# A change to a kernel

A Trainium2 kernel in raw Bass. Each change is traced through the code before it is run; then its result is given, and at the end why.

## The inputs

From the reference program:

~~~python
kernel_name = 'mk_perceiver_d1_seqx_r2_0635d6'
~~~

The reference program's inputs, by name, type and shape:

~~~text
x: float32 [32, 32, 1024]
ctx_512: float32 [32, 257, 256]
L0_xattn_Wq: float32 [1024, 1024]
L0_xattn_Wkv_expand: float32 [2048, 256]
L0_xattn_Wout: float32 [1024, 1024]
L0_attn_nu_log: float32 [128]
L0_attn_theta_log: float32 [128]
L0_attn_B_re: float32 [128, 1024]
L0_attn_B_im: float32 [128, 1024]
L0_attn_C_re: float32 [1024, 128]
L0_attn_C_im: float32 [1024, 128]
L0_attn_D: float32 [1024]
L0_ffn_in_gamma: float32 [1024]
L0_ffn_in_beta: float32 [1024]
L0_ffn_agg_w: float32 [1024, 1024]
L0_ffn_agg_b: float32 [1024]
L0_ffn_pn_gamma: float32 [1024]
L0_ffn_pn_beta: float32 [1024]
L0_ffn_d1_w: float32 [1024, 4096]
L0_ffn_d1_b: float32 [4096]
L0_ffn_d2_w: float32 [4096, 1024]
L0_ffn_d2_b: float32 [1024]
L0_ffn_bc_w: float32 [1024, 1024]
L0_ffn_bc_b: float32 [1024]
L0_ffn_gate_w: float32 [1024, 1024]
L0_ffn_gate_b: float32 [1024]
L0_ffn_out_gamma: float32 [1024]
L0_ffn_out_beta: float32 [1024]
~~~

## The kernel

This version passes the check below. Parts that the changes do not touch are left out, as marked.

~~~python
from contextlib import ExitStack
import concourse.bass as bass
from concourse import mybir
F32 = mybir.dt.float32
I32 = mybir.dt.int32
ALU = mybir.AluOpType
ACT = mybir.ActivationFunctionType
AX = mybir.AxisListType
P = 128
BANK = 512
TWO_PI = 6.283185307179586
MASKED = -1.0e38
LN_EPS = 1e-5
FFN_EPS = 1e-6
class Count:
    def __init__(self, sem):
        self.sem, self.n, self.term = sem, 0, 0
    def one(self, instruction, by=1):
        instruction.then_inc(self.sem, by)
        self.n += by
        return self.term + self.n
    def enter(self, turn, per_turn):
        self.start, self.per_turn, self.term = self.n, per_turn, turn * per_turn
    def leave(self, turns):
        assert self.n - self.start == self.per_turn, (self.n - self.start, self.per_turn)
        self.n, self.term = self.start + turns * self.per_turn, 0
def build(nc, x, xT, ctxT_d, wkT_d, wvT_d, wqT_d, woT_d, bT_d, cT_d, nu_log, theta_log, Dskip,
          in_gamma, in_beta, agg_w, agg_b, pn_gamma, pn_beta, d1_w, d1_b, d2_w, d2_b,
          bc_w, bc_b, gate_w, gate_b, out_gamma, out_beta, out):
    NB, SQ, D = x.shape
    L = 256
    HEADS = 16
    HD = D // HEADS
    KD, KL = D // P, L // P
    BT = P // SQ
    G = NB // BT
    TG = G // 2
    NST = nu_log.shape[0]
    HID = 4 * D
    NJ = 4
    W4 = D // NJ
    H4 = HID // NJ
    STEPS = 4
    assert SQ == 32 and P == NST and L == 2 * P and W4 == 256 and H4 == 2 * BANK and TG * P == BANK
    x_t = x.rearrange("b s d -> (b s) d").rearrange("(g p) d -> g p d", p=P)
    out_t = out.rearrange("b s d -> (b s) d").rearrange("(g p) d -> g p d", p=P)
    with ExitStack() as ctx:
        mem = ctx.enter_context(nc.sbuf_tensor("mem", [P, 53200], F32))
        ps = ctx.enter_context(nc.psum_tensor("ps", [P, 8 * BANK], F32))
        top = [0]
        def take(cols, at=None):
            lo = top[0] if at is None else at
            if at is None:
                top[0] += cols
            assert lo + cols <= 53200, lo + cols
            return mem[:, lo:lo + cols]
        def shaped(ap, **dims):
            return ap.rearrange("p (" + " ".join(dims) + ") -> p " + " ".join(dims), **dims)
        SLOT = 2 * D
        R_WQ = 0
        R_WKV = KD * D
        R_O = R_WKV + KL * 2 * D
        R_WO = R_O + G * D
        R_BC = R_WO + KD * D
        R_T = R_BC + 4 * D
# ... lines 66 to 78 left out
        R_U = R_T + 8 * D
# ... lines 80 to 83 left out
        QUAD, TOK = KD // 2, 2 * P
# ... lines 85 to 91 left out
        x_sum = [[shaped(take(D, R_U + (4 + i) * D), k=QUAD, t=TOK) for i in range(3)],
                 [xcT[0][:, lo, early], xcT[0][:, lo, late], xcT[0][:, hi, early]]]
        x_in = take(D, R_U)
        xd = take(D, R_U + D)
        x2 = take(D, R_U + 2 * D)
        xd_last = take(D, R_U + 3 * D)
        x1 = take(D, R_U + 4 * D)
        x1n = take(D, R_U + 5 * D)
        x1nT = shaped(take(D, R_U + 6 * D), k=KD, t=P)
        top[0] = R_U + 7 * D
        R_STATE = top[0]
        state = [shaped(take(2 * BT * 48), c=2, b=BT, t=48) for _ in range(2)]
        stmp = shaped(take(2 * P), c=2, b=BT, t=SQ)
        R_H = top[0]
        hT = shaped(take(2 * P), c=2, b=BT, t=SQ)
        R_SKIP = top[0]
# ... lines 108 to 134 left out
        R_SPENT = top[0]
# ... lines 136 to 139 left out
        R_EARLY = top[0]
# ... lines 141 to 160 left out
        RING, RES = len(ring), len(resident) + 1
        assert R_STATE + 2 * 2 * BT * 48 + 2 * P == R_U + 8 * D
        LATE = 9
        D1P = 2 * KD
        D2P = HID // P // 2
        PIECES = D1P + D2P
# ... lines 167 to 187 left out
        x2_d = nc.dram_tensor("x2_spill", [G, P, D], F32, kind="Internal").ap()
        gate_d = nc.dram_tensor("gate_spill", [G, P, D], F32, kind="Internal").ap()
        def bank(i, cols=BANK):
            return ps[:, i * BANK:i * BANK + cols]
        TA, TB = bank(0), bank(1)
        def sem(name):
            return ctx.enter_context(nc.semaphore(name))
# ... lines 195 to 219 left out
        probs_zero = sem("probs_zero")
        x_loaded = sem("x_loaded")
        dskip_loaded = sem("dskip_loaded")
        a_full, a_free = sem("a_full"), sem("a_free")
# ... lines 224 to 230 left out
        pT_ready = sem("pT_ready")
        y_full, y_read = sem("y_full"), sem("y_read")
        x1n_ready = sem("x1n_ready")
        xd_ready = sem("xd_ready")
# ... lines 235 to 268 left out
        block = ctx.enter_context(nc.Block())
        K0, V0, K1, V1, PROJ = 0, KD, 2 * KD, 3 * KD, 4 * KD
        NP = KD // 2
        P1, P6, P7, P5, P2, P4, P3 = range(1, 8)
        U2, U3, C22, U4, C11, C21, C12 = range(1, 8)
        Q_END = 7 * 2 * NP
        def q_bank(p, product):
            return bank((1, 2, 3, 0)[(7 * p + product - P1) % 4], TOK)
        def score_bank(t, e):
            if t < TG:
                return bank(4 + 2 * (t // 2) + e)[:, t % 2 * TOK:(t % 2 + 1) * TOK]
            return bank((4 if t == TG + 1 else 6) + e, TOK)
        RESIDENT_Q = [2, 4, 5, 8, 9, 12, 14, 16, 18, 20, 22, 24, 27, 30]
        PARTED_Q = RESIDENT_Q[-1]
        BC_AT = [11, 25, 28, 31]
        STREAMED_Q = [q for q in range(PIECES) if q not in RESIDENT_Q]
        AGG = KD // 2
        OLD = G - 2
        FIRST = [8, 42, 66, 90, 123]
        GAPS = [(2, 0, 1)] + [(2, 2, 1)] * (STEPS - 1)
        HID_A, HID_B = 11, 18
        def gates_after(step, q):
            first = FIRST[step] + sum(GAPS[step])
            return first + (q + 1) * (FIRST[step + 1] - first) // PIECES
        def half_done(step, q):
            u = gates_after(step, q)
            return divmod(u // KD - 1, 2) if u % KD == 0 and u != gates_after(step, q - 1) else None
        def used_to(step, q):
            assert q in STREAMED_Q
            return AGG + step * len(STREAMED_Q) + STREAMED_Q.index(q) + 1
        def piece_source(q):
            return d1_w[q] if q < D1P else d2_w[q - D1P]
        def as_piece(slot, q):
            return shaped(slot, j=NJ, n=BANK) if q < D1P else shaped(slot, j=2, n=D)
        @block.sync
        def _(sp):
            sp.dma_start(ctxT[0], ctxT_d[0]).then_inc(ctx_in[0], 16)
            sp.dma_start(x_all[:, 0:TG, :], x_t[0:TG].rearrange("g p d -> p g d")).then_inc(xs_in[0], 16)
            sp.dma_start(wvT, wvT_d).then_inc(wv_in, 16)
            sp.dma_start(xcT[0], xT[0]).then_inc(xT_in[0], 16)
            for q in range(2):
                sp.dma_start(wqT[:, q], wqT_d[q]).then_inc(wq_in[q], 16)
            sp.dma_start(x_all[:, TG:G, :], x_t[TG:G].rearrange("g p d -> p g d")).then_inc(xs_in[1], 16)
            for q in range(2, 4):
                sp.dma_start(wqT[:, q], wqT_d[q]).then_inc(wq_in[q], 16)
            sp.dma_start(xcT[1], xT[1]).then_inc(xT_in[1], 16)
            sp.dma_start(ctxT[1], ctxT_d[1]).then_inc(ctx_in[1], 16)
            for name, w in (("in_g", in_gamma), ("in_b", in_beta), ("agg_b", agg_b), ("pn_g", pn_gamma),
                            ("pn_b", pn_beta), ("d2_b", d2_b)):
                for j in range(NJ):
                    sp.dma_start(packed[name][32 * j:32 * j + 32, :],
                                 w[None, j * W4:(j + 1) * W4].broadcast_to([32, W4])).then_inc(par_loaded, 16)
            sp.wait_ge(q_full, Q_END)
            sp.dma_start(woT, woT_d).then_inc(wo_in, 16)
            sp.dma_start(bT, bT_d).then_inc(b_in, 16)
            sp.wait_ge(q_read, Q_END)
            sp.dma_start(dskip, Dskip[None, :].broadcast_to([P, D])).then_inc(dskip_loaded, 16)
            sp.wait_ge(proj_full, PROJ)
            sp.dma_start(cT, cT_d).then_inc(c_in, 16)
            def load_resident(r, signal):
                sp.dma_start(as_piece(resident[r], RESIDENT_Q[r]), piece_source(RESIDENT_Q[r])).then_inc(signal, 16)
            sp.wait_ge(s_full, G)
            sp.dma_start(x_in, x_t[0, :, :]).then_inc(x_loaded, 16)
            sp.dma_start(gate_bias, gate_b[None, :].broadcast_to([P, D])).then_inc(gbias_loaded, 16)
            sp.dma_start(shaped(ring[0], j=2, n=D), agg_w[0]).then_inc(slot_in[0], 16)
            def store_x2(g):
                sp.wait_ge(c_read, 2 * g + 3)
                sp.dma_start(x2_d[g, :, :], x2).then_inc(x2_stored, 16)
            def next_x(g):
                sp.wait_ge(y_read, 2 * g)
                sp.dma_start(x_in, x_t[g, :, :]).then_inc(x_loaded, 16)
            next_x(1)
            sp.wait_ge(o_full, 2 * G)
            for m in range(1, AGG):
                sp.dma_start(shaped(ring[m], j=2, n=D), agg_w[m]).then_inc(slot_in[m], 16)
            sp.dma_start(gw, gate_w).then_inc(gw_loaded, 16)
            load_resident(0, res_wkv)
            for i in range(1, G // 2):
                next_x(2 * i)
                store_x2(2 * i - 2)
                next_x(2 * i + 1)
                store_x2(2 * i - 1)
                sp.wait_ge(y_full, 4 * i)
                load_resident(i, res_o)
            sp.wait_ge(y_full, 2 * G)
            load_resident(4, res_o)
            for r in range(5, LATE):
                load_resident(r, res_wo)
            store_x2(G - 2)
            sp.wait_ge(xd_ready, G)
            for j in range(NJ):
                sp.dma_start(d1_bias[32 * j:32 * j + 32, :],
                             d1_b[None, j * H4:(j + 1) * H4].broadcast_to([32, H4])).then_inc(dbias_loaded, 16)
            sp.wait_ge(bu_full, G)
            load_resident(9, res_one[9])
            def load_parted():
                sp.wait_ge(st_in, 2)
                flat = piece_source(PARTED_Q).rearrange("p j n -> p (j n)")
                for i, part in enumerate(parted):
                    sp.dma_start(part, flat[:, parted_at[i]:parted_at[i + 1]]).then_inc(res_one[RES - 1], 16)
            def load_bc(n):
                sp.dma_start(shaped(bc_slot[n], j=2, n=D), bc_w[n]).then_inc(bc_in[n], 16)
# ... lines 371 to 399 left out
            def bring_back(t):
                if t < G - 1:
                    sp.wait_ge(gate_stored, 16 * (2 * t + 3))
                    sp.dma_start(gate_back[:, t, :], gate_d[t, :, :]).then_inc(gate_in[t], 16)
                sp.dma_start(x_back[:, t, :], x2_d[t, :, :]).then_inc(x2_in[t], 16)
# ... lines 405 to 421 left out
        def _(pool):
            chain = Count(pool_chain)
            def then(instruction):
                pool.wait_ge(pool_chain, chain.one(instruction))
            def ones_where_zero(ap, base, pattern, fill=1.0):
                return nc.gpsimd.affine_select(out=ap, in_=ap, compare_op=ALU.not_equal, fill=fill, base=base,
                                               pattern=pattern, channel_multiplier=1)
            then(nc.gpsimd.memset(ident, 0.0))
# ... lines 430 to 442 left out
            def power_of(dst, src, exponent):
                return nc.gpsimd.tensor_tensor(dst, src, exponent, ALU.pow)
            for g in range(2):
                tiles = slice(g * TG, (g + 1) * TG)
# ... lines 447 to 459 left out
            def residual(g, xd=xd):
                pool.wait_ge(var_ready, g + 1)
                power_of(rstd, veps, power).then_inc(rstd_ready, 1)
                if xd is not xd_last and g:
                    pool.wait_ge(c_read, 2 * g + 1)
                if g == 0:
                    pool.wait_ge(dskip_loaded, 16)
                pool.wait_ge(x1n_ready, g + 1)
                nc.gpsimd.tensor_tensor(xd, x1n, dskip, ALU.mult).then_inc(xd_half, 1)
                pool.wait_ge(xd_half, g + 1)
                nc.gpsimd.tensor_tensor(xd, xd, x1, ALU.add).then_inc(xd_ready, 1)
            pool.wait_ge(s_full, G)
            then(nc.gpsimd.memset(h_last, 0.0))
# ... lines 473 to 481 left out
            power_of(zscale[:, 0:OLD], vz[:, 0:OLD], powers8[:, 0:OLD]).then_inc(zr_ready, 1)
            residual(G - 1, xd_last)
            def deviation(n):
                pool.wait_ge(var_ready, n)
                power_of(rstd, veps, power).then_inc(rstd_ready, 1)
# ... lines 487 to 507 left out
        def _(act):
            A = Count(a_free)
            def copy(dst, src):
                return nc.scalar.activation(dst, src, ACT.Copy)
            def bank_a(dst, src=None):
                act.wait_ge(a_full, A.term + A.n + 1)
                A.one(copy(dst, shaped(TA, k=4, n=P) if src is None else src))
            for h in range(4):
                act.dma_start(wkT[:, h], wkT_d[h]).then_inc(wk_in[h], 16)
            act.dma_start(ssm[:, 0:1], nu_log[:, None]).then_inc(ssm_in, 16)
            act.dma_start(ssm[:, 1:2], theta_log[:, None]).then_inc(ssm_in, 16)
            def projected(p, dst):
                act.wait_ge(proj_full, p + 1)
                copy(dst, bank(p % 3)).then_inc(proj_evac, 1)
            def keys(p):
                if p == K1:
                    act.wait_ge(s_full, TG)
                projected(p, kT[:, p % KD, :])
            def values(p):
                if p == V1:
                    act.wait_ge(o_full, 2 * TG)
                t, n = divmod(p % KD, 2)
                projected(p, v[:, t, n * BANK:(n + 1) * BANK])
            def first_product(p):
                act.wait_ge(q_full, 7 * p + P1)
                if p:
                    act.wait_ge(q_read, 7 * (p - 1) + C11)
                copy(q_first, q_bank(p, P1)).then_inc(first_copied, 1)
            def exponentials(t):
                act.wait_ge(shifted_ready, t + 1)
                if t % TG == 0:
                    act.wait_ge(rs_ready, t // TG + 1)
                nc.scalar.activation(soft[(t + 1) % 3], soft[(t + 1) % 3], ACT.Exp, scale=rs8[:, t:t + 1]).then_inc(exp_ready, 1)
            def attended(t):
                for n in range(2):
                    act.wait_ge(o_full, 2 * t + n + 1)
                    copy(oT[:, t, :, 64 * n:64 * n + 64], shaped(bank(4 + n), k=KD, t=64)).then_inc(o_evac, 1)
# ... lines 545 to 588 left out
            def bu(g):
                act.wait_ge(bu_full, g + 1)
                for c in range(2):
                    last = nc.scalar.activation(state[0][:, c, :, 16:16 + SQ],
                                                shaped(bank(6)[:, c * P:(c + 1) * P], b=BT, t=SQ),
                                                ACT.Copy, scale=gam)
                last.then_inc(bu_evac, 1)
# ... lines 596 to 598 left out
            for g in range(G - 1):
                bank_a(x1nT[:, 0:4, :])
                bu(g)
            last = x2_d.rearrange("g (b s) d -> (g b) s d", s=SQ)
# ... lines 603 to 607 left out
            def z_load(t, turned):
                act.wait_ge(b_full, turned)
                act.dma_start(zst, x2_d[t, :, :]).then_inc(zx_loaded, 16)
            def z_norm(t):
                act.wait_ge(zx_loaded, 16 * t + 16)
                act.wait_ge(zshift_ready, 1 if t < OLD else 2)
                nc.scalar.activation(zst, zst, ACT.Identity, scale=zscale[:, t:t + 1], bias=zshift[:, t:t + 1])\
                    .then_inc(z_ready, 1)
            def tanh(tile, sums):
                act.wait_ge(g_read, sums + 2)
                nc.scalar.activation(tile, tile, ACT.Tanh, scale=0.5).then_inc(tanh_ready, 1)
            def store_gate(t, n):
                tanh(gate_out, 2 * t + n + 1)
                act.wait_ge(tanh_ready, 2 * t + n + 1)
                act.dma_start(gate_d[t, :, n * BANK:(n + 1) * BANK], gate_out).then_inc(gate_stored, 16)
            def half_gate(step, q):
                t, n = half_done(step, q)
                if n == 0:
                    if t + 1 < G:
                        z_norm(t + 1)
                        store_gate(t, 0)
                    return
                if t + 1 < G:
                    bank_a(zT[:, 0:4, :])
                if t + 2 < G:
                    z_load(t + 2, G + t + 2 + step + (1 if q >= HID_B else 0))
                store_gate(t, 1)
            def gelu(step, i):
                act.wait_ge(hsum_ready, 2 * step + i + 1)
                part = hid[:, i * BANK:(i + 1) * BANK]
                nc.scalar.activation(part, part, ACT.Gelu).then_inc(hid_ready, 1)
            def thought():
                bank_a(tT, shaped(TA[:, 0:2 * P], c=2, m=P))
            act.wait_ge(y_read, 2 * G)
            act.dma_start(zst, x2_d[0, :, :]).then_inc(zx_loaded, 16)
            bank_a(x1nT[:, 0:4, :])
            z_norm(0)
            bu(G - 1)
            act.wait_ge(c_read, 2 * G - 1)
            bank_a(zT[:, 0:4, :])
            act.wait_ge(b_full, G + 1)
            copy(zT[:, 4:8, :], shaped(TB, k=4, n=P)).then_inc(b_free, 1)
            z_load(1, G + 1)
            thought()
            z_norm(1)
            for step in range(STEPS):
                thought()
                if step == 0:
                    store_gate(0, 0)
                for q in range(PIECES):
                    if q == KD:
                        gelu(step, 0)
                    if q == HID_A:
                        bank_a(hidT[:, 0:4, :])
                    if q == 2 * KD:
                        gelu(step, 1)
                    if half_done(step, q):
                        half_gate(step, q)
            thought()
            tanh(gate_back[:, G - 1, :], 2 * G)
            act.wait_ge(tail_in, 32)
            nc.scalar.activation(t_gamma, t_gamma, ACT.Copy, scale=float(D) ** 0.5).then_inc(gamma_ready, 1)
            for t in range(G):
                act.wait_ge(nm_ready, t + 1)
# ... lines 672 to 678 left out
        def _(dve):
            chain = Count(dve_chain)
            B = Count(b_free)
            def then(instruction):
                dve.wait_ge(dve_chain, chain.one(instruction))
            def bank_b(dst, src=None):
                dve.wait_ge(b_full, B.term + B.n + 1)
                B.one(nc.vector.tensor_copy(dst, shaped(TB, k=4, n=P) if src is None else src))
            def settled():
                dve.sem_inc(passed_dve, 1)
            def norm(dst, src, n):
                dve.wait_ge(rstd_ready, n + 1)
                return nc.vector.tensor_scalar(dst, src, mv[:, 0:1], rstd, ALU.subtract, ALU.mult)
            col = [ssm[:, i:i + 1] for i in range(20)]
            ts, tt, stt = nc.vector.tensor_scalar, nc.vector.tensor_tensor, nc.vector.scalar_tensor_tensor
# ... lines 694 to 725 left out
            def last_weights():
                nc.vector.memset(last_weight[:, 0, SQ - 1:SQ], 1.0)
                then(nc.vector.memset(last_weight[:, 1, SQ - 1:SQ], 0.0))
                for l in range(5):
                    s = 2 ** l
                    near, far = slice(SQ - s, SQ), slice(SQ - 2 * s, SQ - s)
                    a, b, nb = (apow[:, l, i:i + 1] for i in range(3))
                    re, im = last_weight[:, 0], last_weight[:, 1]
                    then(ts(last_weight[:, :, far], last_weight[:, :, near], a, None, ALU.mult))
                    chain.one(stt(re[:, far], im[:, near], nb, re[:, far], ALU.mult, ALU.add))
                    then(stt(im[:, far], re[:, near], b, im[:, far], ALU.mult, ALU.add))
            def tile_stats(t):
                if t % TG == 0:
                    dve.wait_ge(xs_in[t // TG], 16)
                for i in range(2):
                    ins = nc.vector.bn_stats(s6[:, i, :], x_all[:, t, i * BANK:(i + 1) * BANK])
                    chain.one(ins) if i == 0 else then(ins)
                settled()
                then(nc.vector.bn_aggr(mv8[:, t, :], s6))
            def mean_diagonals(g):
                tiles = slice(g * TG, (g + 1) * TG)
                ts(veps8[:, tiles], mv8[:, tiles, 1], LN_EPS, float(HD), ALU.add, ALU.mult).then_inc(v8_ready, 1)
                if g:
                    dve.wait_ge(mean_full, g)
                for t in range(TG):
                    last = ts(diag[:, t, :], ident, mv8[:, g * TG + t, 0:1], None, ALU.mult)
                last.then_inc(mean_diag, 1)
            def centre(g, ks):
                dve.wait_ge(mean_full, g + 1)
                dve.wait_ge(xT_in[g], 16)
                for k in ks:
                    tt(xcT[g][:, k, :], xcT[g][:, k, :], bank((3, 6)[g]), ALU.subtract).then_inc(xc_ready, 1)
            def wq_s12(p):
                w, (s1, s2, s4) = wqT[:, p], wq_sum[p]
                dve.wait_ge(wq_in[p], 16)
                tt(s1, w[:, lo, P:2 * P], w[:, hi, P:2 * P], ALU.add).then_inc(wq_sums, 1)
                dve.wait_ge(wq_sums, 4 * p + 1)
                tt(s2, s1, w[:, lo, 0:P], ALU.subtract).then_inc(wq_sums, 1)
            def wq_s34(p):
                w, (s1, s2, s4) = wqT[:, p], wq_sum[p]
                tt(w[:, lo, P:2 * P], w[:, lo, 0:P], w[:, lo, P:2 * P], ALU.subtract).then_inc(wq_sums, 1)
                dve.wait_ge(wq_sums, 4 * p + 2)
                tt(s4, w[:, hi, 0:P], s2, ALU.subtract).then_inc(wq_sums, 1)
            def x_t1(g):
                dve.wait_ge(xc_ready, KD * (g + 1))
                if g:
                    dve.wait_ge(q_full, 7 * (NP - 1) + P1)
                tt(x_sum[g][0], xcT[g][:, lo, late], xcT[g][:, lo, early], ALU.subtract).then_inc(x_sums, 1)
            def x_t2(g):
                dve.wait_ge(x_sums, 4 * g + 1)
                if g:
                    dve.wait_ge(q_full, 7 * (NP - 1) + P7)
                tt(x_sum[g][1], xcT[g][:, hi, late], x_sum[g][0], ALU.subtract).then_inc(x_sums, 1)
            def x_t3(g):
                tt(xcT[g][:, lo, late], xcT[g][:, hi, late], xcT[g][:, lo, late], ALU.subtract).then_inc(x_sums, 1)
            def x_t4(g):
                dve.wait_ge(x_sums, 4 * g + 2)
                if g:
                    dve.wait_ge(q_full, 7 * (NP - 1) + P2)
                tt(x_sum[g][2], xcT[g][:, hi, early], x_sum[g][1], ALU.subtract).then_inc(x_sums, 1)
            def u2(p):
                dve.wait_ge(first_copied, p + 1)
                dve.wait_ge(q_full, 7 * p + P6)
                if p:
                    dve.wait_ge(q_read, 7 * p)
                tt(q_u2, q_first, q_bank(p, P6), ALU.add).then_inc(q_read, 1)
            def u3(p):
                dve.wait_ge(q_full, 7 * p + P7)
                dve.wait_ge(q_read, 7 * p + U2)
                tt(q_u3, q_u2, q_bank(p, P7), ALU.add).then_inc(q_read, 1)
            def quarter22(p):
                dve.wait_ge(q_full, 7 * p + P5)
                dve.wait_ge(q_read, 7 * p + U3)
                tt(qT[:, NP + p % NP, late], q_u3, q_bank(p, P5), ALU.add).then_inc(q_read, 1)
            def u4(p):
                tt(q_u2, q_u2, q_bank(p, P5), ALU.add).then_inc(q_read, 1)
            def quarter11(p):
                dve.wait_ge(q_full, 7 * p + P2)
                tt(qT[:, p % NP, early], q_first, q_bank(p, P2), ALU.add).then_inc(q_read, 1)
            def quarter21(p):
                dve.wait_ge(q_full, 7 * p + P4)
                tt(qT[:, NP + p % NP, early], q_u3, q_bank(p, P4), ALU.add).then_inc(q_read, 1)
            def quarter12(p):
                dve.wait_ge(q_full, 7 * p + P3)
                dve.wait_ge(q_read, 7 * p + U4)
                tt(qT[:, p % NP, late], q_u2, q_bank(p, P3), ALU.add).then_inc(q_read, 1)
            def shifted(t):
                dve.wait_ge(s_full, t + 2 - t % 2 if t < TG else t + 1)
                sc = soft[(t + 1) % 3]
                if t >= 3:
                    dve.wait_ge(pT_ready, t - 2)
                mask = causal[:, None, :].broadcast_to([P, HEADS // 2, SQ])
                for e in range(2):
                    ins = tt(sc[:, e::2, :], shaped(score_bank(t, e), h=HEADS // 2, k=SQ), mask, ALU.add)
                    chain.one(ins) if e == 0 else ins.then_inc(s_read, 1)
                dve.wait_ge(s_read, t + 1)
                then(nc.vector.reduce_max(mx, sc, axis=AX.X))
                tt(sc, sc, mx[:, :, None].broadcast_to([P, HEADS, SQ]), ALU.subtract)\
                    .then_inc(shifted_ready, 1)
            def weights(t):
                sc = soft[(t + 1) % 3]
                dve.wait_ge(exp_ready, t + 1)
                then(nc.vector.reduce_sum(rs, sc, axis=AX.X))
                then(nc.vector.reciprocal(ri, rs))
                then(tt(sc, sc, ri[:, :, None].broadcast_to([P, HEADS, SQ]), ALU.mult))
            def turned_weights(t):
                sc = soft[(t + 1) % 3]
                if t == 0:
                    dve.wait_ge(probs_zero, 1)
                if t:
                    dve.wait_ge(o_full, 2 * t)
                for j in range(BT):
                    r = slice(32 * j, 32 * j + 32)
                    last = nc.vector.transpose(probsT[r, :, 32 * j:32 * j + SQ], sc[r].rearrange("p h k -> p (h k)"))
                last.then_inc(pT_ready, 1)
# ... lines 841 to 918 left out
            quarter21(5)
            quarter12(5)
            shifted(3)
            weights(2)
            u2(6)
            u3(6)
            turned_weights(2)
            quarter22(6)
            u4(6)
            quarter11(6)
            quarter21(6)
            weights(3)
            quarter12(6)
            turned_weights(3)
            u2(7)
            u3(7)
            quarter22(7)
            u4(7)
            quarter11(7)
            quarter21(7)
            quarter12(7)
            powers()
            last_weights()
            def residual(g, n):
                h = slice(n * BANK, (n + 1) * BANK)
                if n == 0:
                    dve.wait_ge(x_loaded, 16 * g + 16)
                if g == 0:
                    dve.wait_ge(pT_ready, G - 2 + n)
                dve.wait_ge(y_full, 2 * g + n + 1)
                tt(x1[:, h], x_in[:, h], bank(2 + n), ALU.add).then_inc(y_read, 1)
                dve.wait_ge(y_read, 2 * g + n + 1)
                settled()
                ins = nc.vector.bn_stats(s6[:, n, :], x1[:, h])
                if n == 0:
                    chain.one(ins)
                    return
                then(ins)
                settled()
                then(nc.vector.bn_aggr(mv, s6))
                nc.vector.tensor_scalar_add(veps, mv[:, 1:2], LN_EPS).then_inc(var_ready, 1)
                if g:
                    norm(x1n, x1, g).then_inc(x1n_ready, 1)
            def level(l):
                s, src, dst = 2 ** l, state[l % 2], state[(l + 1) % 2]
                a, b, nb = (apow[:, l, i:i + 1] for i in range(3))
                now, old = slice(16, 16 + SQ), slice(16 - s, 16 - s + SQ)
                to = dst[:, :, :, now] if l < 4 else hT
                then(stt(stmp.rearrange("p c b t -> p (c b) t"),
                         src.rearrange("p c b t -> p (c b) t")[:, :, old], a,
                         src.rearrange("p c b t -> p (c b) t")[:, :, now], ALU.mult, ALU.add))
                chain.one(stt(to[:, 0], src[:, 1, :, old], nb, stmp[:, 0], ALU.mult, ALU.add))
                ins = stt(to[:, 1], src[:, 0, :, old], b, stmp[:, 1], ALU.mult, ALU.add)
                then(ins) if l < 4 else ins.then_inc(h_ready, 1)
            def recurrence(g):
                dve.wait_ge(bu_evac, g + 2)
                for l in range(5):
                    level(l)
            def last_state():
                dve.wait_ge(bu_evac, G + 1)
                u = state[0].rearrange("p c b t -> p (c b) t")[:, :, 16:16 + SQ]
                shape = [P, 2, 2 * BT, SQ]
                then(tt(last_product, u[:, None, :, :].broadcast_to(shape),
                        last_weight[:, :, None, :].broadcast_to(shape), ALU.mult))
                then(nc.vector.reduce_sum(last_sum.rearrange("p w c b -> p (w c b)"),
                                          last_product.rearrange("p w m t -> p (w m) t"), axis=AX.X))
                new = slice(NB - BT, NB)
                tt(h_last[:, 0, new], last_sum[:, 0, 0], last_sum[:, 1, 1], ALU.subtract).then_inc(hl_ready, 1)
                tt(h_last[:, 1, new], last_sum[:, 0, 1], last_sum[:, 1, 0], ALU.add).then_inc(hl_ready, 1)
            def add_half(g, n, xd, at):
                h = slice(n * BANK, (n + 1) * BANK)
                dve.wait_ge(c_full, 2 * g + n + 1)
                tt(x2[:, h], xd[:, h], bank(at + n), ALU.add).then_inc(c_read, 1)
            def state_stats(g):
                dve.wait_ge(c_read, 2 * g + 3)
                settled()
                for i in range(2):
                    ins = nc.vector.bn_stats(s6x[:, i, :], x2[:, i * BANK:(i + 1) * BANK])
                    chain.one(ins) if i == 0 else then(ins)
                settled()
                then(nc.vector.bn_aggr(mvx, s6x))
                chain.one(nc.vector.tensor_copy(mvz[:, g, :], mvx))
            def add_states(g, first):
                dve.wait_ge(xd_ready, g + 1)
                if not first:
                    dve.wait_ge(x2_stored, 16 * g)
                for n in range(2):
                    add_half(g, n, xd, 4)
                state_stats(g)
            def z_variances(lo, hi):
                dve.wait_ge(dve_chain, chain.n)
                ts(vz[:, lo:hi], mvz[:, lo:hi, 1], LN_EPS, None, ALU.add).then_inc(zv_ready, 1)
            def z_shifts(lo, hi, n):
                dve.wait_ge(zr_ready, n)
                then(tt(zshift[:, lo:hi], mvz[:, lo:hi, 0], zscale[:, lo:hi], ALU.mult))
                ts(zshift[:, lo:hi], zshift[:, lo:hi], -1.0, None, ALU.mult).then_inc(zshift_ready, 1)
            shifted(4)
            weights(4)
            turned_weights(4)
            shifted(5)
            shifted(6)
            weights(5)
            turned_weights(5)
            weights(6)
            turned_weights(6)
            shifted(7)
            weights(7)
            turned_weights(7)
            residual(0, 0)
            residual(0, 1)
            dve.sem_inc(c_read, 1)
            dve.wait_ge(o_full, 2 * G)
            norm(x1n, x1, 0).then_inc(x1n_ready, 1)
            dve.wait_ge(c_in, 16)
            nc.vector.tensor_scalar_mul(cT[:, 1, :], cT[:, 1, :], -1.0).then_inc(c_negated, 1)
            for g in range(1, G):
                bank_b(x1nT[:, 4:8, :])
                dve.wait_ge(xd_ready, g)
                residual(g, 0)
                recurrence(g - 1)
                residual(g, 1)
                if g < G - 1:
                    add_states(g - 1, g == 1)
                if g == OLD:
                    z_variances(0, OLD)
            z_shifts(0, OLD, 1)
            bank_b(x1nT[:, 4:8, :])
            add_states(G - 2, False)
            dve.sem_inc(g_read, 2)
            dve.sem_inc(gate_stored, 16)
            B.n += 1
            last_state()
            level(0)
            st_n = Count(st_in)
            def row_stats(src, factor, eps):
                then(nc.vector.bn_stats(s6f, src))
                st_n.one(tt(s24, s6f[:, None, :].broadcast_to([P, NJ, 6]),
                            group_mask[:, :, None].broadcast_to([P, NJ, 6]), ALU.mult))
                dve.wait_ge(st_full, st_n.n)
                settled()
                then(nc.vector.bn_aggr(mv, bank(7)[:, 0:24]))
                ts(veps, mv[:, 1:2], factor, eps, ALU.mult, ALU.add).then_inc(var_ready, 1)
            def row_norm(src, gamma, beta, n):
                then(stt(tn, src, mv[:, 0:1], gamma, ALU.subtract, ALU.mult))
                dve.wait_ge(rstd_ready, n + 1)
                stt(tn, tn, rstd, beta, ALU.mult, ALU.add).then_inc(tn_ready, 1)
            dve.wait_ge(par_loaded, 16 * 6 * NJ)
            dve.wait_ge(old_loaded, 16 * NJ)
            dve.wait_ge(const_ready, 3)
            dve.wait_ge(cl_full, 1)
            then(tt(th, bank(6)[:, 0:W4], th_old, ALU.add))
            row_stats(th, 1.0 + FFN_EPS, LN_EPS * FFN_EPS)
            row_norm(th, packed["in_g"], packed["in_b"], G)
            for l in range(1, 5):
                level(l)
            dve.wait_ge(slot_used, AGG)
            then(tt(th, bank(6)[:, 0:W4], packed["agg_b"], ALU.add))
            def gate_sum(t, n):
                h = slice(n * BANK, (n + 1) * BANK)
                to = gate_out if t < G - 1 else gate_back[:, t, h]
                dve.wait_ge(g_full, 2 * t + n + 1)
                if t < G - 1:
                    dve.wait_ge(gate_stored, 16 * (2 * t + n + 1))
                tt(to, bank(4 + n), gate_bias[:, h], ALU.add).then_inc(g_read, 1)
            def hidden_sum(step, i):
                h = slice(i * BANK, (i + 1) * BANK)
                dve.wait_ge(slot_used, used_to(step, (i + 1) * KD - 1))
                tt(hid[:, h], bank(2 + i), d1_bias[:, h], ALU.add).then_inc(hsum_ready, 1)
            def half_gate(step, q):
                t, n = half_done(step, q)
                gate_sum(t, n)
                if n and t + 1 < G:
                    bank_b(zT[:, 4:8, :])
            dve.wait_ge(gbias_loaded, 16)
            dve.wait_ge(dbias_loaded, 16 * NJ)
            for step in range(STEPS):
                row_stats(th, 1.0, FFN_EPS)
                row_norm(th, packed["pn_g"], packed["pn_b"], step + G + 1)
                if step == 0:
                    dve.wait_ge(x2_stored, 16 * (G - 1))
                    for n in range(2):
                        add_half(G - 1, n, xd_last, 2)
                    gate_sum(0, 0)
                then(tt(thb, th, packed["d2_b"], ALU.add))
# ... lines 1103 to 1105 left out
                for q in range(PIECES):
# ... lines 1107 to 1112 left out
                    if q == HID_B:
                        bank_b(hidT[:, 4:8, :])
                    if half_done(step, q):
                        half_gate(step, q)
# ... lines 1117 to 1128 left out
            def gated(t, n):
                h = slice(n * BANK, (n + 1) * BANK)
                if n == 0:
                    dve.wait_ge(gate_in[t], 16) if t < G - 1 else dve.wait_ge(tanh_ready, 2 * G - 1)
                dve.wait_ge(bb_full, 2 * t + n + 1)
                stt(gate_back[:, t, h], gate_back[:, t, h], 1.0, bank(2 + 2 * (t % 2) + n), ALU.add, ALU.mult)\
                    .then_inc(bb_read, 1)
            def summed(t):
                dve.wait_ge(x2_in[t], 16)
                dve.wait_ge(bb_read, 2 * t + 2)
                if t >= 2:
                    dve.wait_ge(nm_ready, t - 1)
                stt(gate_back[:, t, :], x_back[:, t, :], zscale[:, t:t + 1], gate_back[:, t, :], ALU.mult, ALU.add,
                    accum_out=t_sum[t % 2]).then_inc(sum_ready, 1)
            def minus_mean(t):
                dve.wait_ge(sum_ready, t + 1)
                if t >= 2:
                    dve.wait_ge(ssd_ready, t - 1)
                    dve.wait_ge(c_ready, t - 1)
                ts(t_nm[t % 2], t_sum[t % 2], -1.0 / D, None, ALU.mult).then_inc(nm_ready, 1)
            def centred(t):
                dve.wait_ge(nm_ready, t + 1)
                if t >= 2:
                    dve.wait_ge(fin_ready, 2 * t - 2)
                stt(t_c[t % 2], gate_back[:, t, :], t_nm[t % 2], t_gamma, ALU.add, ALU.mult).then_inc(c_ready, 1)
            def finish(t):
                dve.wait_ge(rs_done, t + 1)
                dve.wait_ge(c_ready, t + 1)
                for n in range(2):
                    h = slice(n * BANK, (n + 1) * BANK)
                    dve.wait_ge(xb_full, 2 * t + n + 1)
                    stt(x_back[:, t, h], t_c[t % 2][:, h], t_rs[t % 2], bank((0, 6)[t % 2] + n), ALU.mult, ALU.add)\
                        .then_inc(fin_ready, 1)
# ... lines 1162 to 1179 left out
        def _(pe):
            A, B = Count(a_full), Count(b_full)
            def four(fulls, free, dst, blocks):
                if not (isinstance(fulls.term, int) and fulls.term + fulls.n == 0):
                    pe.wait_ge(free, fulls.term + fulls.n)
                for i, b in enumerate(blocks):
                    last = nc.tensor.transpose(dst[:, i * P:(i + 1) * P], b, ident)
                fulls.one(last)
            def bank_a(*blocks):
                four(A, a_free, TA, blocks)
            def bank_b(*blocks):
                four(B, b_free, TB, blocks)
            def cols(ap, *ks):
                return [ap[:, k * P:(k + 1) * P] for k in ks]
            def product(dst, lhsTs, rhss):
                for k, (l, r) in enumerate(zip(lhsTs, rhss)):
                    last = nc.tensor.matmul(dst, l, r, start=(k == 0), stop=(k == len(lhsTs) - 1))
                return last
            def free_bank(p):
                if p >= 3:
                    pe.wait_ge(proj_evac, p - 2)
            def keys(p):
                c, g = p % KD, p // K1
                if c % 2 == 0:
                    pe.wait_ge(wk_in[c // 2], 16)
                if c == 0:
                    pe.wait_ge(ctx_in[g], 16)
                free_bank(p)
                product(bank(p % 3), [wkT[:, c // 2, k, (c % 2) * P:(c % 2 + 1) * P] for k in range(KL)],
                        [ctxT[g][:, k, :] for k in range(KL)]).then_inc(proj_full, 1)
            def values(p):
                t, n = divmod(p % KD, 2)
                g = p // V1
                if p == V0:
                    pe.wait_ge(wv_in, 16)
                free_bank(p)
                product(bank(p % 3), [ctxT[g][:, k, t * P:(t + 1) * P] for k in range(KL)],
                        [wvT[:, k, n * BANK:(n + 1) * BANK] for k in range(KL)]).then_inc(proj_full, 1)
            def quarter_product(to, w, xs):
                for k in range(QUAD):
                    last = nc.tensor.matmul(to, w[:, k, :], xs[:, k, :], start=k == 0, stop=k == QUAD - 1)
                last.then_inc(q_full, 1)
            def q1(p):
                c, g = p % NP, p // NP
                if g == 0:
                    pe.wait_ge(wq_in[c], 16)
                if c == 0:
                    pe.wait_ge(xc_ready, KD * g + QUAD)
                pe.wait_ge(q_read, 7 * (p - 1) + U4) if p else pe.wait_ge(proj_evac, K1 - 2)
                quarter_product(q_bank(p, P1), wqT[:, c, lo, 0:P], xcT[g][:, lo, early])
            def q6(p):
                c, g = p % NP, p // NP
                pe.wait_ge(wq_sums, 4 * c + 2)
                pe.wait_ge(x_sums, 4 * g + 2)
                pe.wait_ge(q_read, 7 * (p - 1) + C11) if p else pe.wait_ge(proj_evac, K1 - 1)
                quarter_product(q_bank(p, P6), wq_sum[c][1], x_sum[g][1])
            def q7(p):
                c, g = p % NP, p // NP
                pe.wait_ge(wq_sums, 4 * c + 3)
                pe.wait_ge(x_sums, 4 * g + 3)
                if p:
                    pe.wait_ge(q_read, 7 * (p - 1) + C21)
                quarter_product(q_bank(p, P7), wqT[:, c, lo, P:2 * P], xcT[g][:, lo, late])
            def q5(p):
                c, g = p % NP, p // NP
                pe.wait_ge(q_read, 7 * (p - 1) + C12) if p else pe.wait_ge(proj_evac, K1)
                quarter_product(q_bank(p, P5), wq_sum[c][0], x_sum[g][0])
            def q2(p):
                c, g = p % NP, p // NP
                pe.wait_ge(first_copied, p + 1)
                quarter_product(q_bank(p, P2), wqT[:, c, hi, 0:P], xcT[g][:, hi, early])
            def q4(p):
                c, g = p % NP, p // NP
                pe.wait_ge(x_sums, 4 * g + 4)
                pe.wait_ge(q_read, 7 * p + U2)
                quarter_product(q_bank(p, P4), wqT[:, c, hi, P:2 * P], x_sum[g][2])
            def q3(p):
                c, g = p % NP, p // NP
                pe.wait_ge(wq_sums, 4 * c + 4)
                pe.wait_ge(q_read, 7 * p + U3)
                quarter_product(q_bank(p, P3), wq_sum[c][2], xcT[g][:, hi, late])
            def means(g):
                pe.wait_ge(mean_diag, g + 1)
                nc.tensor.matmul(bank((3, 6)[g]), ones, diag.rearrange("p t n -> p (t n)"), start=True, stop=True)\
                    .then_inc(mean_full, 1)
            def score(t, cs=range(KD)):
                for c in cs:
                    pe.wait_ge(q_read, 7 * (NP * (t // TG) + c % NP + 1))
                    if t >= TG:
                        pe.wait_ge(proj_evac, K1 + c + 1)
                    for e in range(2):
                        for j in range(BT):
                            r, q = slice(64 * e, 64 * e + HD), slice(t % TG * P + 32 * j, t % TG * P + 32 * j + SQ)
                            last = nc.tensor.matmul(score_bank(t, e)[32 * j:32 * j + SQ, c * SQ:(c + 1) * SQ],
                                                    qT[r, c, q], kT[r, c, q], start=True, stop=True)
                    if c == KD - 1:
                        last.then_inc(s_full, 1)
            def score_all(c):
                for t in range(TG):
                    score(t, [c])
            def weighted(t):
                pe.wait_ge(pT_ready, t + 1)
                pe.wait_ge(proj_evac, (V0 if t < TG else V1) + 2 * (t % TG) + 2)
                if t:
                    pe.wait_ge(o_evac, 2 * t)
# ... lines 1285 to 1307 left out
            def rest(p):
                q5(p)
                q2(p)
                q4(p)
                q3(p)
# ... lines 1313 to 1373 left out
            def project(g, n, ks=range(KD)):
                if n == 0 and ks[0] == 0:
                    pe.wait_ge(o_evac, 2 * g + 2)
                if g and ks[0] == 0:
                    pe.wait_ge(y_read, 2 * g - 1 + n)
                for k in ks:
                    last = nc.tensor.matmul(bank(2 + n), oT[:, g, k, :], woT[:, k, n * BANK:(n + 1) * BANK],
                                            start=(k == 0), stop=(k == KD - 1))
                if ks[-1] == KD - 1:
                    last.then_inc(y_full, 1)
# ... lines 1384 to 1424 left out
            def transpose_x1n(g):
                pe.wait_ge(x1n_ready, g + 1)
                bank_a(*cols(x1n, 0, 1, 2, 3))
                bank_b(*cols(x1n, 4, 5, 6, 7))
            def inputs(g):
                pe.wait_ge(bu_evac, g + 1)
                for c in range(2):
                    for k in range(KD):
                        if c == 0 and k == 0:
                            pe.wait_ge(a_free, A.n)
                        if c == 0 and k == 4:
                            pe.wait_ge(b_free, B.n)
                        last = nc.tensor.matmul(bank(6)[:, c * P:(c + 1) * P], bT[:, c, k, :], x1nT[:, k, :],
                                                start=(k == 0), stop=(k == KD - 1))
                last.then_inc(bu_full, 1)
            def outputs(g, first, at=4):
                pe.wait_ge(h_ready, g + 1)
                for n in range(2):
                    if not first:
                        pe.wait_ge(c_read, 2 * g + n)
                    product(bank(at + n), [hT[:, c].rearrange("p b t -> p (b t)") for c in range(2)],
                            [cT[:, c, n * BANK:(n + 1) * BANK] for c in range(2)]).then_inc(c_full, 1)
# ... lines 1447 to 1468 left out
            def z_transposes(t):
                pe.wait_ge(z_ready, t + 1)
                bank_a(*cols(zst, 0, 1, 2, 3))
                bank_b(*cols(zst, 4, 5, 6, 7))
                turned[t] = (A.n, B.n)
            def gates(count):
# ... lines 1475 to 1492 left out
            def stats(n):
                pe.wait_ge(st_in, n)
                nc.tensor.matmul(bank(7)[:, 0:24], same_row, small[:, 107:131], start=True, stop=True)\
                    .then_inc(st_full, 1)
            def transposed_thought(n):
                pe.wait_ge(tn_ready, n)
                bank_a(*cols(tn, 0, 1))
                return A.n
            def streamed(m):
                pe.wait_ge(slot_in[m % RING], 16 * (m // RING + 1))
            def rows_product(n, chunks):
                for c in range(2):
                    k = 2 * n + c
                    for j in range(NJ):
                        last = nc.tensor.matmul(bank(6)[32 * j:32 * j + 32, 0:W4],
                                                tT[:, k % 2, 32 * (k // 2):32 * (k // 2) + 32],
                                                chunks[:, c, j * W4:(j + 1) * W4],
                                                start=(k == 0), stop=(k == KD - 1))
                return last
            def last_tokens():
                def rows(j):
                    return bank(6)[32 * j:32 * j + 32, 0:W4]
                pe.wait_ge(pick_ready, 1)
                pe.wait_ge(bu_evac, G + 1)
# ... lines 1517 to 1520 left out
                for j in range(NJ):
                    nc.tensor.matmul(rows(j), row_pick[:, 0:NB], xd_last[:, j * W4:(j + 1) * W4], start=False, stop=False)
                pe.wait_ge(hl_ready, 2)
                for c in range(2):
# ... lines 1525 to 1545 left out
            def parted_cols(lo):
                i = max(i for i in range(len(parted)) if parted_at[i] <= lo)
                return parted[i][:, lo - parted_at[i]:lo - parted_at[i] + W4]
            m = AGG
            for step in range(STEPS):
# ... lines 1551 to 1558 left out
                for q in range(PIECES):
# ... lines 1560 to 1563 left out
                    if q == HID_B:
                        pe.wait_ge(hid_ready, 2 * step + 2)
                        bank_b(*cols(hid, 4, 5, 6, 7))
                        second_half = B.n
                    if q in RESIDENT_Q:
                        if step == 0 and q in arrival:
                            pe.wait_ge(*arrival[q])
                        piece = None if q == PARTED_Q else as_piece(resident[RESIDENT_Q.index(q)], q)
                    else:
                        streamed(m)
                        piece = as_piece(ring[m % RING], q)
                        m += 1
                    if q < D1P:
# ... lines 1577 to 1579 left out
                        for j in range(NJ):
                            last = nc.tensor.matmul(bank(2 + i)[32 * j:32 * j + 32, :],
                                                    tT[:, k % 2, 32 * (k // 2):32 * (k // 2) + 32],
                                                    piece[:, j, :], start=(k == 0), stop=(k == KD - 1))
                    else:
                        c, jp = divmod(q - D1P, 2)
                        if c == 0 and jp == 0:
# ... lines 1587 to 1589 left out
                        for jj in range(2):
                            j = 2 * jp + jj
                            for n in range(NJ):
                                last = nc.tensor.matmul(bank(6)[32 * n:32 * n + 32, 0:W4],
                                                        hidT[:, c, 32 * j:32 * j + 32],
                                                        parted_cols(jj * D + n * W4) if q == PARTED_Q
                                                        else piece[:, jj, n * W4:(n + 1) * W4],
                                                        start=(c == 0 and j == 0), stop=(q == PIECES - 1 and jj == 1))
                    if q not in RESIDENT_Q:
# ... lines 1599 to 1610 left out
            def broadcast(t):
                for n in range(2):
                    if t == 0:
                        pe.wait_ge(bc_ready, n + 1)
                    if t >= 2:
                        pe.wait_ge(bb_read, 2 * t - 3 + n)
                    nc.tensor.matmul(bank(2 + 2 * (t % 2) + n), spread[:, t, :],
                                     bcast.rearrange("p j n -> p (j n)")[:, n * BANK:(n + 1) * BANK],
                                     start=True, stop=True).then_inc(bb_full, 1)
            def skipped(t):
                pe.wait_ge(x2_in[t], 16)
                for n in range(2):
                    h = slice(n * BANK, (n + 1) * BANK)
                    if t >= 2:
                        pe.wait_ge(fin_ready, 2 * t - 3 + n)
                    to = bank((0, 6)[t % 2] + n)
                    nc.tensor.matmul(to, ident, x_back[:, t, h], start=True, stop=False)
                    nc.tensor.matmul(to, ident, t_beta[:, h], start=False, stop=True).then_inc(xb_full, 1)
# ... lines 1629 to 1636 left out
_LAID = ["L0_attn_nu_log", "L0_attn_theta_log", "L0_attn_D",
# ... lines 1638 to 1640 left out
def kernel(**inputs):
# ... lines 1642 to 1650 left out
    def rows(w, *split):
        return w.reshape(-1, 128, *split)
    laid = {
        "x": x,
# ... lines 1655 to 1672 left out
    for name, a in laid.items():
        a = _np.ascontiguousarray(a)
        arrays[f"in_{name}_dram"] = a
        args.append(nc.dram_tensor(f"in_{name}_dram", a.shape, _mybir.dt.from_np(a.dtype), kind="ExternalInput").ap())
    args.append(nc.dram_tensor("out_0_dram", x.shape, _mybir.dt.float32, kind="ExternalOutput").ap())
    build(nc, *args)
    r = _run(nc, [arrays], core_ids=[0])
    return r.results[0]["out_0_dram"]
~~~

## The check

Each version is built for the chip and then run in the instruction-level simulator with its race detector on. The run must end, and the outputs must be finite and agree with the reference within bounds. A version can fail by a data race, a semaphore race, a deadlock, NaN or inf, wrong values, a read of memory that it has not written, or a refusal by the build. The simulator fills memory that was never written with NaN and refuses most reads of bytes that still belong to an earlier tile.

## Change 1, to the kernel above

~~~diff
--- before.py
+++ after.py
@@ -296,6 +296,8 @@
         def used_to(step, q):
             assert q in STREAMED_Q
             return AGG + step * len(STREAMED_Q) + STREAMED_Q.index(q) + 1
+        def x_of(g):
+            return x_in if g < G - 1 else xd_last
         def piece_source(q):
             return d1_w[q] if q < D1P else d2_w[q - D1P]
         def as_piece(slot, q):
@@ -336,7 +338,7 @@
                 sp.dma_start(x2_d[g, :, :], x2).then_inc(x2_stored, 16)
             def next_x(g):
                 sp.wait_ge(y_read, 2 * g)
-                sp.dma_start(x_in, x_t[g, :, :]).then_inc(x_loaded, 16)
+                sp.dma_start(x_of(g), x_t[g, :, :]).then_inc(x_loaded, 16)
             next_x(1)
             sp.wait_ge(o_full, 2 * G)
             for m in range(1, AGG):
@@ -638,7 +640,7 @@
                 nc.scalar.activation(part, part, ACT.Gelu).then_inc(hid_ready, 1)
             def thought():
                 bank_a(tT, shaped(TA[:, 0:2 * P], c=2, m=P))
-            act.wait_ge(y_read, 2 * G)
+            act.wait_ge(y_read, 2 * G - 2)
             act.dma_start(zst, x2_d[0, :, :]).then_inc(zx_loaded, 16)
             bank_a(x1nT[:, 0:4, :])
             z_norm(0)
@@ -946,7 +948,7 @@
                 if g == 0:
                     dve.wait_ge(pT_ready, G - 2 + n)
                 dve.wait_ge(y_full, 2 * g + n + 1)
-                tt(x1[:, h], x_in[:, h], bank(2 + n), ALU.add).then_inc(y_read, 1)
+                tt(x1[:, h], x_of(g)[:, h], bank(2 + n), ALU.add).then_inc(y_read, 1)
                 dve.wait_ge(y_read, 2 * g + n + 1)
                 settled()
                 ins = nc.vector.bn_stats(s6[:, n, :], x1[:, h])
@@ -1041,8 +1043,8 @@
                     add_states(g - 1, g == 1)
                 if g == OLD:
                     z_variances(0, OLD)
+            bank_b(x1nT[:, 4:8, :])
             z_shifts(0, OLD, 1)
-            bank_b(x1nT[:, 4:8, :])
             add_states(G - 2, False)
             dve.sem_inc(g_read, 2)
             dve.sem_inc(gate_stored, 16)
~~~

### Trace

1. The hunks, in order.
   - A new helper `x_of(g)` returns `x_in` for g < G-1, else `xd_last`.
   - `next_x` sends the DMA to `x_of(g)` (semaphores `y_read`, `x_loaded`).
   - The ScalarE queue waits for `y_read` at 2G-2 instead of 2G before the first `zst` load.
   - The DVE `residual` reads `x_of(g)[:, h]`.
   - After the DVE loop, `bank_b(x1nT[:, 4:8, :])` moves ahead of `z_shifts(0, OLD, 1)`.

2. Sizes. `TG * P == BANK` gives TG = 4, so G = 8 and OLD = 6. `W4 == 256` gives D = 1024. `x_in` is columns R_U to R_U+D, and `xd_last` is R_U+3D to R_U+4D. Both are [P, 1024] F32, so the DMA shapes agree. `x_of` sits in build scope, ahead of both users.

3. Who writes what is read? For g = 0, `x_in` is loaded directly. `next_x(1)` to `next_x(6)` still fill `x_in`. `next_x(7)` comes from i = 3 and fills `xd_last`. `residual(7, 0)` waits `x_loaded` for 16*7+16 = 128 and then reads `xd_last`. Source and reader use the same name for every g.

4. Can `x_loaded` reach 128 from mixed increments? `next_x(7)` waits `y_read` 14, which needs `residual(6, 1)`. That needs `residual(6, 0)` to have passed `x_loaded` 112. Load 6 is therefore complete before load 7 is issued. The DMA page of the Trainium skill warns against two DMAs in flight on one semaphore; only one is in flight here.

5. Does Pool overwrite `xd_last` too early? Pool's `residual(G - 1, xd_last)` waits `var_ready` 8 and `x1n_ready` 8, then runs `tensor_tensor(xd, x1n, dskip, ALU.mult)`. On DVE, `residual(7, n)` waits `y_read` 15 and 16 after its reads, before the statistics that lead to `var_ready` and the norm. Both reads precede Pool's write, and the DMA completed before those reads.

6. Does the new DMA into `xd_last` hit an earlier tenant? The printed alias nearby, `x_sum[0]`, starts at R_U+4D, outside the range. At `y_read` 14, seven tiles are through `residual`, so the attention softmax (through `turned_weights(7)`) has been passed in DVE order. Pool's earlier residuals use `xd` at R_U+D. The layout lines around R_U are partly left out, but no printed access conflicts.

7. Is `zst` free at `y_read` 14? Its allocation is left out. If it shares `x_in`, the last `x_in` reads are now `residual(6, 0)` and `residual(6, 1)`, whose completions make `y_read` 14, and no later load uses `x_in`. The lowered count fits exactly.

8. Is `x2_d[0]` stored when the earlier DMA reads it? `add_states(1, False)` runs in DVE loop g = 2 and waits `x2_stored` 16, so store 0 has landed. The increments of `residual(6)` come four trips later. `y_read` 14 carries that order to the ScalarE queue. Only DVE increments `y_read`, so the threshold has one meaning.

9. Did the old wait at 16 protect later ScalarE work? The next operation is `bank_a(x1nT[:, 0:4, :])`. Its `a_full` count needs `transpose_x1n(7)`, hence `x1n_ready` 8, which DVE produces after `y_read` 16. `bu(7)`, which overwrites `state[0]`, also needs `bu_full` 8 behind that chain, after `recurrence(6)`. Only the `zst` DMA moves earlier.

10. Can the DVE swap lock up? `bank_b` waits for PE's tile-7 transposes. These need `x1n_ready` 8 plus `a_free` and `b_free` from tile 6; the loops before provide them. `z_norm(0)` waits `zshift_ready` 1, but ScalarE does its tile-7 `bank_a` before that. PE's `inputs(7)` needs the A and B copies, neither of which needs `zshift`. DVE then reaches `z_shifts`, whose `zr_ready` 1 comes from Pool ahead of Pool's `residual(7)`, already needed for `x1n_ready` 8. No cycle closes.

11. Does the swap alter counts or data? `bank_b` advances only B, and its position among the B users is unchanged. `z_shifts` advances `chain` and `zshift_ready` as before. The operands `mvz`, `zscale`, `zshift` and `x1nT` are disjoint in use. `chain` values at later waits are identical.

12. Legality: the `residual` add still takes one SBUF and one PSUM input, and the DMA target is SBUF.

13. Forecast: no printed line produces a fault. The riskiest new access is the early `zst` load, closed by `y_read` 14 after the last `x_in` read, if `zst` lies there; the left-out layout is the remaining doubt. A pass is expected.

Verdict before the run: it passes the check (chance of passing: 86 in 100).

### Result

The version passed the check.

## Why change 1 passed

A near version failed with a semaphore race:

~~~text
SemaphoreRace: DVE (I-1848) waits for semaphore $142 x_loaded >= 112, which can be met by SP (I-127) (incremented it to 112) and also by SP (I-130) (incremented it to 128): on hardware the wait may pass after either.
~~~

From that version to this one:

~~~diff
--- before.py
+++ after.py
@@ -338,6 +338,5 @@
                 sp.dma_start(x2_d[g, :, :], x2).then_inc(x2_stored, 16)
             def next_x(g):
-                if g < G - 1:
-                    sp.wait_ge(y_read, 2 * g)
+                sp.wait_ge(y_read, 2 * g)
                 sp.dma_start(x_of(g), x_t[g, :, :]).then_inc(x_loaded, 16)
             next_x(1)
~~~

The easiest place to break was `x_loaded`. Tile 7 now has its own buffer, `xd_last`, so refilling `x_in` no longer forces its load to follow tile 6's reads, yet all eight loads still count on one semaphore. `next_x` keeps `sp.wait_ge(y_read, 2 * g)`: for g = 7 it waits for 14. That value needs both adds of `residual(6, n)`, and the first of them runs only after `dve.wait_ge(x_loaded, 16 * g + 16)`, 112 for g = 6, has passed. So load 7 is issued only when nothing still waits for 112.

The near version skipped that wait for g = G - 1. Its message names the result: DVE waits for `x_loaded >= 112`, and both I-127 (to 112) and I-130 (to 128) can meet it. I-127 is likely load 6 and I-130 load 7. The separate destination did not help, because the count was shared.

The rule comes from the message, and the Trainium skill's DMA page gives the chip's reason: engines of two DMAs in flight on one semaphore can fill a count before the earlier data has all landed. Whether `xd_last` is free at `y_read` 14, and whether `zst` shares `x_in`, rests partly on left-out layout; the simulator's pass reports no conflict there.

The trace in hindsight. The forecast was right. Step 4 decided it: load 7 waits for `y_read` 14, which lies behind `residual(6, 0)` having passed `x_loaded` 112, and the near version shows the race when that wait goes. Step 13 ranked the early `zst` load as riskiest instead, though the printed failure concerned `x_loaded`. Steps 6 and 7 rested on left-out layout lines; the pass settles in the simulator that the earlier tenants of `xd_last` and the early `zst` load do not collide. It settles nothing about a chip, where no version was run.

To carry over. When one load of a series sharing a completion semaphore moves to its own buffer, check that it is still issued only after the waiter for the previous count has passed or after the loads which that count covers have completed, since the semaphore stays shared although the buffer does not.
